# A change to a kernel

A Trainium2 kernel in raw Bass. Each change is traced through the code before it is run; then its result is given, and at the end why.

## The inputs

From the reference program:

~~~python
kernel_name = 'mk_sandwich_d1_jaxref_r2_cee8a8'
~~~

The reference program's inputs, by name, type and shape:

~~~text
L0_attn_x: float32 [16, 1024, 512]
L0_attn_means: float32 [8, 512]
L0_attn_prompt_weight: float32 [16, 512]
L0_attn_x_proj_weight: float32 [64, 512]
L0_attn_dt_projs_weight: float32 [512, 32]
L0_attn_dt_projs_bias: float32 [512]
L0_attn_A_logs: float32 [512, 16]
L0_attn_Ds: float32 [512]
L0_ffn_routing_token: float32 [512]
L0_ffn_light_gamma: float32 [512]
L0_ffn_light_w1: float32 [512, 256]
L0_ffn_light_b1: float32 [256]
L0_ffn_light_w2: float32 [256, 512]
L0_ffn_light_b2: float32 [512]
L0_ffn_heavy_gamma: float32 [512]
L0_ffn_heavy_w1: float32 [512, 2048]
L0_ffn_heavy_b1: float32 [2048]
L0_ffn_heavy_w2: float32 [2048, 512]
L0_ffn_heavy_b2: float32 [512]
~~~

## The kernel

This version passes the check below. Parts that the changes do not touch are left out, as marked.

~~~python
import math
from contextlib import ExitStack
import concourse.bass as bass
from concourse import mybir
P = 128
F32 = mybir.dt.float32
F32R = mybir.dt.float32r
BF16 = mybir.dt.bfloat16
U32 = mybir.dt.uint32
I32 = mybir.dt.int32
ALU = mybir.AluOpType
ACT = mybir.ActivationFunctionType
AX = mybir.AxisListType.X
LN_EPS = 1e-5
NORM_EPS = 1e-12
NUM_HEAVY = 512
# ... lines 17 to 29 stand in the diff
    NJ = NUM_HEAVY // P
# ... lines 31 to 36 stand in the diff
    xl_dram = nc.dram_tensor("residual_and_light", [B * L, 2 * D], F32, kind="Internal").ap()
    x_rows = x.rearrange("b (t p) d -> b p t d", p=P)
    xs_rows = xs_dram.rearrange("(b t p) d -> b p t d", p=P, t=NT)
    ys_rows = ys_dram.rearrange("(b t p) d -> b p t d", p=P, t=NT)
    xl_rows = xl_dram.rearrange("(b t p) d -> b p t d", p=P, t=NT)
    out_flat = out.rearrange("b l d -> (b l) d")
    out_rows = out.rearrange("b (t p) d -> b p t d", p=P)
    def row(view, b):
        return view[bass.ds(b, 1)].rearrange("a p t d -> (a p) t d")
    def at(i, h, per, k):
        return i * (2 * per) + (per * h + k)
    with ExitStack() as ctx:
        def sb(name, shape, dt=F32, c=ctx):
            return c.enter_context(nc.sbuf_tensor(name, shape, dt))
        def sem(name, c=ctx):
            return c.enter_context(nc.semaphore(name))
        gates = sem("gates_passed")
        def gate(eng, signal, value):
            eng.wait_ge(signal, value)
            eng.sem_inc(gates, 1)
        bank = [ctx.enter_context(nc.psum_tensor(f"bank{n}", [P, 512], F32)) for n in range(8)]
        ident = sb("ident", [P, P])
        ones = sb("ones", [P, P])
        positions = sb("positions", [P, (B + 2) * NT], U32)
        bounds = sb("bounds", [K, 2 * B])
        scores = sb("scores", [P, B * NT])
# ... lines 63 to 69 stand in the diff
            means_sb = sb("means_sb", [K, D], c=c)
            means_sq = sb("means_sq", [K, D], c=c)
            mnorm = sb("mnorm", [K, 4], c=c)
            mhalf = sb("mhalf", [K, 1], c=c)
            means_ts = sb("means_ts", [P, ND, K], c=c)
            prompt_ts = sb("prompt_ts", [P, ND, NS], c=c)
            loads = sem("setup_loads", c)
            made = sem("setup_made", c)
            chain = sem("setup_chain", c)
            powered = sem("setup_powered", c)
            product = sem("setup_product", c)
            block = c.enter_context(nc.Block())
            @block.sync
            def _(sp):
                sp.dma_start(means_sb[:, :], means).then_inc(loads, 16)
                sp.dma_start(means_ts[:, :, :], means_t.rearrange("(c p) k -> p c k", p=P)).then_inc(loads, 16)
                sp.dma_start(prompt_ts[:, :, :], prompt_t.rearrange("(c p) n -> p c n", p=P)).then_inc(loads, 16)
            @block.gpsimd
            def _(pool):
                pool.memset(ident[:, :], 0.0).then_inc(made, 1)
                pool.memset(ones[:, :], 1.0).then_inc(made, 1)
                pool.memset(half[:, :], 0.5).then_inc(made, 1)
                pool.memset(neg_half[:, :], -0.5).then_inc(made, 1)
                pool.memset(mhalf[:, :], 0.5).then_inc(made, 1)
# ... lines 94 to 100 stand in the diff
                pool.tensor_tensor(mnorm[:, 1:2], mnorm[:, 0:1], mhalf[:, :], ALU.pow).then_inc(powered, 1)
            @block.vector
            def _(dve):
                dve.wait_ge(loads, 48)
                dve.tensor_tensor(means_sq[:, :], means_sb[:, :], means_sb[:, :], ALU.mult).then_inc(chain, 1)
                dve.wait_ge(chain, 1)
                dve.tensor_reduce(mnorm[:, 0:1], means_sq[:, :], AX, ALU.add).then_inc(chain, 1)
                dve.wait_ge(powered, 1)
                dve.tensor_scalar(mnorm[:, 2:3], mnorm[:, 1:2], NORM_EPS, None, ALU.max).then_inc(chain, 1)
                dve.wait_ge(chain, 3)
                dve.reciprocal(mnorm[:, 3:4], mnorm[:, 2:3]).then_inc(chain, 1)
                dve.wait_ge(chain, 4)
                dve.tensor_scalar(means_sq[:, :], means_sb[:, :], mnorm[:, 3:4], None, ALU.mult).then_inc(chain, 1)
# ... lines 114 to 123 stand in the diff
                                        ident[0:K, 0:K])
                last.then_inc(product, 1)
                for c_ in range(ND):
                    last = pe.matmul(bank[1][0:K, 0:NS], means_ts[:, c_, :], prompt_ts[:, c_, :],
                                     start=(c_ == 0), stop=(c_ == ND - 1))
                last.then_inc(product, 1)
        with ExitStack() as c:
            xa = [sb(f"xa{n}", [P, NT, D], c=c) for n in range(2)]
            xt = [sb(f"xt{n}", [P, ND, P], c=c) for n in range(2)]
            stats = sb("stats", [P, NT, 6], c=c)
            moments = sb("moments", [P, NT, 2], c=c)
            var_eps = sb("var_eps", [P, NT], c=c)
            rstd = sb("rstd", [P, NT], c=c)
            std = sb("std", [P, NT], c=c)
            norm = sb("norm", [P, NT], c=c)
            rnorm = sb("rnorm", [P, NT], c=c)
            cosines = sb("cosines", [P, NT, K], c=c)
            best = sb("best", [P, NT], c=c)
            is_best = sb("is_best", [P, NT, K], c=c)
            candidate = sb("candidate", [P, NT, K], c=c)
            cluster = sb("cluster", [P, NT], c=c)
            cluster_ids = sb("cluster_ids", [P, NT, K], c=c)
            cluster_ids_m = sb("cluster_ids_m", [P, NT, K], c=c)
            ids_i = sb("ids_i", [P, NT, K], I32, c=c)
            onehot = sb("onehot", [P, K, NT], BF16, c=c)
            below = sb("below", [P, NT, K], BF16, c=c)
            upto = sb("upto", [P, NT, K], BF16, c=c)
# ... lines 151 to 155 left out
            before = sb("before", [P, KT], c=c)
# ... lines 157 to 168 left out
            turned = sem("sort_turned", c)
# ... lines 170 to 173 left out
            chain = sem("sort_chain", c)
            targets = sem("sort_targets", c)
            scattered = [sem(f"sort_scattered{n}", c) for n in range(2)]
            turn = bank[0:2]
            cos_ps = bank[2]
            count_ps = bank[3]
# ... lines 180 to 189 left out
            def _(pool):
# ... lines 191 to 194 left out
                pool.iota(ids_i[:, :, :], pattern=[[0, NT], [1, K]], base=0, channel_multiplier=0).then_inc(made, 1)
# ... lines 196 to 200 left out
                pool.tensor_scalar(cluster_ids_m[:, :, :], cluster_ids[:, :, :], -float(K), None,
# ... lines 202 to 214 left out
            def _(act):
                act.sem_inc(turned_sb, 2)
                with act.Fori(0, PAIRS) as i:
                    for h in range(2):
                        for t in range(NT):
                            act.wait_ge(turned, at(i, h, NT, t + 1))
                            act.wait_ge(cos_done, at(i, h, NT, t + 1))
                            act.activation(xt[t % 2][:, :, :].rearrange("p c q -> p (c q)"), turn[t % 2][:, :],
                                           ACT.Copy).then_inc(turned_sb, 1)
            @block.tensor
            def _(pe):
                pe.wait_ge(made, 8)
                pe.sem_inc(cos_done, 2)
                def turn_tile(i, h, t):
                    pe.wait_ge(normed, at(i, h, NT, t + 1))
                    pe.wait_ge(turned_sb, at(i, h, NT, t + 1))
                    for c_ in range(ND):
                        last = pe.transpose(turn[t % 2][:, c_ * P:(c_ + 1) * P], xa[h][:, t, c_ * P:(c_ + 1) * P],
                                            ident[:, :])
                    last.then_inc(turned, 1)
                def cos_tile(i, h, t):
                    pe.wait_ge(turned_sb, at(i, h, NT, t + 3))
                    for c_ in range(ND):
                        last = pe.matmul(cos_ps[:, t * K:(t + 1) * K], xt[t % 2][:, c_, :], mean_dirs[:, c_, :],
                                         start=(c_ == 0), stop=(c_ == ND - 1))
                    last.then_inc(cos_done, 1)
                with pe.Fori(0, PAIRS) as i:
                    for h in range(2):
# ... lines 243 to 251 left out
                        for e, mask in enumerate((below, upto)):
                            for t in range(NT):
                                last = pe.matmul(count_ps[0:K, 2 * KT + e:2 * KT + e + 1], mask[:, t, :],
# ... lines 255 to 257 left out
            def _(dve):
                LINKS = 15
                dve.wait_ge(made, 8)
                with dve.Fori(0, PAIRS) as i:
                    for h in range(2):
                        links = [0]
                        def link(ins):
                            links[0] += 1
                            ins.then_inc(chain, 1)
                            dve.wait_ge(chain, at(i, h, LINKS, links[0]))
# ... lines 268 to 284 left out
                        wide = [P, NT, K]
                        link(dve.tensor_tensor(cosines[:, :, :], cos_ps[:, 0:KT].rearrange("p (t k) -> p t k", k=K),
# ... lines 287 to 290 left out
                        link(dve.scalar_tensor_tensor(out=candidate[:, :, :], in0=is_best[:, :, :], scalar=-float(K),
# ... lines 292 to 305 left out
                        link(dve.tensor_reduce(place_in_seq[:, :], chosen[:, :].rearrange("p (k t) -> p t k", t=NT),
                                               AX, ALU.add))
                        col = (i * 2 + h) * NT
                        dve.tensor_scalar(positions[:, bass.ds(col, NT)], place_in_seq[:, :], first_row[:, :], None,
                                          ALU.add)
                        dve.tensor_scalar(bounds[:, bass.ds((i * 2 + h) * 2, 2)], count_ps[0:K, 2 * KT:2 * KT + 2],
                                          0.0, None, ALU.add)
                        dve.tensor_scalar(target[h][:, :], place_in_seq[:, :], first_row[:, :], None,
                                          ALU.add).then_inc(targets, 1)
                        dve.wait_ge(targets, at(i, h, 1, 1))
                        link(dve.tensor_scalar(first_row[:, :], first_row[:, :], float(L), None, ALU.add))
                        assert links[0] == LINKS, links[0]
        with ExitStack() as c:
            ITEMS = NS * ND
            raw = sb("raw", [P, NT, D], c=c)
            acc = [sb(f"acc{n}", [P, NT, D], c=c) for n in range(2)]
            feat = [sb(f"feat{n}", [P, ND, L], c=c) for n in range(2)]
            delta = [sb(f"delta{n}", [P, ND, L], c=c) for n in range(2)]
            decay = [sb(f"decay{n}", [P, L], c=c) for n in range(2)]
            drive = [sb(f"drive{n}", [P, L], c=c) for n in range(4)]
            states = [sb(f"states{n}", [P, L], c=c) for n in range(2 * ND)]
            b_rows = [sb(f"b_rows{n}", [P, L], c=c) for n in range(2)]
            proj = sb("proj", [P, L], c=c)
            b_parts = [sb(f"b_parts{n}", [P, L], BF16, c=c) for n in range(2)]
            c_cols = [sb(f"c_cols{n}", [P, NT, NS], c=c) for n in range(2)]
# ... lines 331 to 337 stand in the diff
            d_row = sb("d_row", [P, D], c=c)
            select = sb("select", [P, NS, P], BF16, c=c)
            pieces = sb("pieces", [P, 2, 512], c=c)
            soft = [pieces[:, n, :] for n in range(2)]
            in_cluster = pieces[0:K, :, :].rearrange("k m q -> k (m q)")
            stats = sb("y_stats", [P, NT, 6], c=c)
            moments = sb("y_moments", [P, NT, 2], c=c)
            var_eps = sb("y_var_eps", [P, NT], c=c)
            rstd = sb("y_rstd", [P, NT], c=c)
            wloads = sem("scan_weights", c)
            made = sem("scan_consts", c)
            a_made = sem("scan_a", c)
            loaded = sem("scan_loaded", c)
            stored = [sem(f"scan_stored{n}", c) for n in range(2)]
            turned = sem("scan_turned", c)
            turned_out = sem("scan_turned_out", c)
            in_cluster_done = sem("scan_in_cluster", c)
            split = sem("scan_split", c)
            softs = sem("scan_softs", c)
            soft_steps = sem("scan_soft_steps", c)
            deltas = sem("scan_deltas", c)
            driven = sem("scan_feat_times_delta", c)
            skipped = sem("scan_skip", c)
            b_spread = sem("scan_b_spread", c)
# ... lines 362 to 372 left out
            chain = sem("scan_chain", c)
            turn = bank[0:2]
            b_ps = bank[2:4]
            state_ps = bank[4:8]
            BANKS = len(state_ps)
            HALVES = 2 * ND
            T_PROJ, T_C, T_DELTA = NT, NT + 2, NT + 4
            TURNS = NT + 4 + HALVES
            STEPS = [[0, 1], [2, 3], [4, 5], [6, 7], [T_PROJ], [T_PROJ + 1], [T_C, T_C + 1], [T_DELTA, T_DELTA + 1]]\
                + [[T_DELTA + g] for g in range(2, HALVES)]
            NORMALISE_STATE, SPLIT_STATE, SKIP_STATE = 4, 8, 5
            POWER_STATE = 2
            ACT_LAG = 2
            assert len(STEPS) + ACT_LAG <= NS
            block = c.enter_context(nc.Block())
            def all_sequences(eng, main):
                main(0, 0, True, False)
                main(0, 1, False, False)
                with eng.Fori(1, PAIRS - 1) as i:
                    for h in range(2):
                        main(i, h, False, False)
                main(PAIRS - 1, 0, False, False)
                main(PAIRS - 1, 1, False, True)
            @block.sync
# ... lines 397 to 403 stand in the diff
                    (d_row[:, :], ds.partition_broadcast(P)),
                ):
                    sp.dma_start(dst, src, allow_slow_non_contiguous=True).then_inc(wloads, 16)
                def main(i, h, first, last):
                    seq = i * 2 + h
                    if not last:
                        sp.wait_ge(skipped, at(i, h, 1, 1))
                        sp.dma_start(raw[:, :, :], row(xs_rows, i * 2 + (h + 1))).then_inc(loaded, 16)
                    if not first:
                        store(i, h, i * 2 + (h - 1))
                    if last:
                        store(i, h + 1, seq)
                def store(i, h, seq):
                    sp.wait_ge(normed, at(i, h, NT, 0))
                    sp.dma_start(row(ys_rows, seq), acc[(h + 1) % 2][:, :, :]).then_inc(stored[(h + 1) % 2], 16)
                sp.dma_start(raw[:, :, :], row(xs_rows, 0)).then_inc(loaded, 16)
                all_sequences(sp, main)
                for h in range(2):
                    sp.wait_ge(stored[h], 16 * PAIRS)
            @block.gpsimd
            def _(pool):
                pool.memset(select[:, :, :], 0.0).then_inc(made, 1)
                pool.memset(b_parts[0][:, :], 0.0).then_inc(made, 1)
                pool.memset(b_parts[1][:, :], 0.0).then_inc(made, 1)
                pool.iota(states[0][0:K, :].bitcast(I32), pattern=[[1, L]], base=0, channel_multiplier=0).then_inc(made, 1)
                pool.wait_ge(made, 4)
                pool.tensor_copy(places[:, :], states[0][0:K, :].bitcast(I32)).then_inc(made, 1)
                for part in range(3):
                    pool.affine_select(out=select[:, :, :], in_=select[:, :, :], compare_op=ALU.not_equal, fill=1.0,
                                       base=-32 * part, pattern=[[-1, NS], [0, P]],
                                       channel_multiplier=1).then_inc(made, 1)
                    pool.wait_ge(made, 6 + part)
                pool.sem_inc(drives, 2 * ND)
                def power(i, h):
                    pool.wait_ge(var_done, at(i, h, 1, 0))
                    pool.tensor_tensor(rstd[:, :], var_eps[:, :], neg_half[:, :], ALU.pow).then_inc(pow_done, 1)
                def main(i, h, first, last):
                    for n in range(NS):
                        pool.wait_ge(b_ready, at(i, h, NS, n + 2))
                        for c_ in range(ND):
                            g = n * ND + c_
                            if n == 0:
                                pool.wait_ge(driven, at(i, h, ND, c_ + 1))
                            pool.wait_ge(scans, at(i, h, ITEMS, g + 1))
                            pool.tensor_tensor(drive[g % 4][:, :], feat[h][:, c_, :], b_rows[n % 2][:, :],
                                               ALU.mult).then_inc(drives, 1)
                        if n == POWER_STATE and not first:
                            power(i, h)
                    if last:
                        power(i, h + 1)
                all_sequences(pool, main)
# ... lines 455 to 461 stand in the diff
                act.activation(flat_a, flat_a, ACT.Copy, scale=-1.0).then_inc(a_made, 1)
                act.wait_ge(a_made, 2)
                act.sem_inc(turned_out, 2)
                act.sem_inc(b_ready, 1)
                def spread(i, h, n):
                    act.wait_ge(b_spread, at(i, h, NS, n + 1))
                    act.wait_ge(drives, at(i, h, ITEMS, ND * (n + 1)))
                    for m in range(2):
                        last = act.activation(b_rows[n % 2][:, m * 512:(m + 1) * 512], b_ps[m][:, :], ACT.Copy)
                    last.then_inc(b_ready, 1)
                def item(i, h, k):
                    ps = turn[k % 2]
                    act.wait_ge(turned, at(i, h, TURNS, k + 1))
                    if k < T_PROJ:
                        act.activation(feat[h % 2][:, :, k * P:(k + 1) * P],
                                       ps[:, :].rearrange("p (c q) -> p c q", c=ND), ACT.Copy).then_inc(turned_out, 1)
                    elif k < T_C:
                        m = k - T_PROJ
# ... lines 480 to 487 stand in the diff
                        act.wait_ge(deltas, at(i, h, HALVES, g + 1))
                        act.activation(soft[g % 2], ps[:, :], ACT.Abs,
                                       bias=bias[:, c_:c_ + 1]).then_inc(soft_steps, 1)
                        act.activation(delta[h % 2][:, c_, m * 512:(m + 1) * 512], ps[:, :], ACT.Relu,
                                       bias=bias[:, c_:c_ + 1]).then_inc(turned_out, 1)
                        act.wait_ge(soft_steps, at(i, h, 2 * HALVES, 2 * g + 1))
                        act.activation(soft[g % 2], soft[g % 2], ACT.Exp, scale=-1.0).then_inc(soft_steps, 1)
                        act.wait_ge(soft_steps, at(i, h, 2 * HALVES, 2 * g + 2))
                        act.activation(soft[g % 2], soft[g % 2], ACT.Ln, bias=one_bias[:, :])\
                           .then_inc(softs, 1)
                def main(i, h, first, last):
                    for n in range(NS):
                        for c_ in range(ND):
                            g = n * ND + c_
                            if n == 0:
                                act.wait_ge(deltas, at(i, h, HALVES, 2 * c_ + 2) + 2)
                            act.wait_ge(scans, at(i, h, ITEMS, g + 3))
                            act.activation(decay[g % 2][:, :], delta[h][:, c_, :], ACT.Exp,
                                           scale=a_neg[:, c_, n:n + 1]).then_inc(decays, 1)
                            if c_ == 1 and (n + 1 < NS or not last):
                                spread(i, h, n + 1)
                            if c_ == 1 and not last and 0 <= n - ACT_LAG < len(STEPS):
                                for k in STEPS[n - ACT_LAG]:
                                    item(i, h + 1, k)
                for k in range(TURNS):
                    item(0, 0, k)
                spread(0, 0, 0)
                all_sequences(act, main)
# ... lines 516 to 522 stand in the diff
                    if n % NS == 0:
                        pe.wait_ge(split, at(i, h + n // NS, 5, 5))
                    for m in range(2):
                        last = pe.matmul(b_ps[m][:, :], select[:, n % NS, :],
                                         b_parts[(h + n // NS) % 2][:, m * 512:(m + 1) * 512], start=True, stop=True)
                    last.then_inc(b_spread, 1)
                def item(i, h, k):
                    ps = turn[k % 2]
                    if k == 0:
                        pe.wait_ge(loaded, at(i, h, 16, 16))
                    pe.wait_ge(turned_out, at(i, h, TURNS, k + 1))
                    if k < T_PROJ:
                        for c_ in range(ND):
                            last = pe.transpose(ps[:, c_ * P:(c_ + 1) * P], raw[:, k, c_ * P:(c_ + 1) * P], ident[:, :])
                    elif k < T_C:
# ... lines 538 to 554 stand in the diff
                        pe.wait_ge(turned_out, at(i, h, TURNS, T_C) + 2)
                        last = pe.matmul(ps[:, :], wdt[DT_ROW:DT_ROW + R, c_ * P:(c_ + 1) * P],
                                         proj[DT_ROW:DT_ROW + R, m * 512:(m + 1) * 512], start=True, stop=True)
                    last.then_inc(turned, 1)
                def main(i, h, first, last):
                    for n in range(NS):
                        pe.wait_ge(scans, at(i, h, ITEMS, ND * (n + 1) + 4))
                        for t in range(NT):
                            pe.wait_ge(added, at(i, h, NS * NT, n * NT + t + 1))
                            for c_ in range(ND):
                                end = pe.transpose(state_ps[t % BANKS][:, c_ * P:(c_ + 1) * P],
                                                   states[(n % 2) * ND + c_][:, t * P:(t + 1) * P], ident[:, :])
                            end.then_inc(states_turned, 1)
                            if t == BANKS - 1:
                                if n + 2 < NS or not last:
                                    spread(i, h, n + 2)
                        if not last and n < len(STEPS):
                            for k in STEPS[n]:
                                item(i, h + 1, k)
                for k in range(TURNS):
                    item(0, 0, k)
                for n in range(2):
                    spread(0, 0, n)
                all_sequences(pe, main)
# ... lines 579 to 585 stand in the diff
                def clusters(i, h):
                    dve.tensor_scalar(bound[:, :], bounds[:, bass.ds((i * 2 + h) * 2, 2)], 0.0, None,
                                      ALU.add).then_inc(chain, 1)
                    dve.wait_ge(chain, at(i, h, 2, 1))
                    dve.tensor_scalar(in_cluster, places[:, :], bound[:, 0:1], None, ALU.is_ge).then_inc(chain, 1)
                    dve.wait_ge(chain, at(i, h, 2, 2))
                    dve.scalar_tensor_tensor(out=in_cluster, in0=places[:, :], scalar=bound[:, 1:2],
                                             in1=in_cluster, op0=ALU.is_lt, op1=ALU.mult)\
                       .then_inc(in_cluster_done, 1)
                def split_b(i, h):
# ... lines 596 to 601 stand in the diff
                           .then_inc(split, 1)
                        dve.wait_ge(split, at(i, h, 5, n + 1))
                        dve.tensor_copy(parts[0:rows, :], proj[0:rows, :]).then_inc(split, 1)
                def step_size(i, h, g):
                    c_, m = g // 2, g % 2
                    dve.wait_ge(softs, at(i, h, HALVES, g + 1))
                    piece = delta[h % 2][:, c_, m * 512:(m + 1) * 512]
                    dve.tensor_tensor(piece, piece, soft[g % 2], ALU.add).then_inc(deltas, 1)
                    if m:
                        dve.wait_ge(turned, at(i, h, TURNS, T_DELTA))
                        dve.wait_ge(deltas, at(i, h, HALVES, g + 1) + 2)
                        dve.tensor_tensor(feat[h % 2][:, c_, :], feat[h % 2][:, c_, :], delta[h % 2][:, c_, :],
                                          ALU.mult).then_inc(driven, 1)
                def skip(i, h, wait_stored):
                    dve.wait_ge(turned, at(i, h, TURNS, T_PROJ))
                    if wait_stored:
                        dve.wait_ge(stored[h % 2], i * 16 + 16 * (h // 2))
                    dve.tensor_tensor(acc[h % 2][:, :, :], raw[:, :, :],
                                      d_row[:, :].unsqueeze(1).to_broadcast([P, NT, D]), ALU.mult).then_inc(skipped, 1)
                def scan(i, h, n, c_):
                    g = n * ND + c_
                    if c_ == 0:
                        dve.wait_ge(states_turned, at(i, h, NS * NT, (n + 1) * NT))
                    dve.wait_ge(decays, at(i, h, ITEMS, g + 1))
                    dve.wait_ge(drives, at(i, h, ITEMS, g + 1 + 2 * ND))
                    dve.tensor_tensor_scan(states[(n % 2) * ND + c_][:, :], decay[g % 2][:, :],
                                           drive[g % 4][:, :], 0.0, ALU.mult, ALU.add).then_inc(scans, 1)
                def add(i, h, n, c_):
                    if c_ == 0:
                        if n == 0:
                            dve.wait_ge(skipped, at(i, h, 1, 1))
                        else:
                            dve.wait_ge(added, at(i, h, NS * NT, n * NT + BANKS))
                    for t in range(c_ * NT // ND, (c_ + 1) * NT // ND):
                        dve.wait_ge(states_turned, at(i, h, NS * NT, n * NT + t + 1 + 2 * NT))
                        dve.scalar_tensor_tensor(out=acc[h % 2][:, t, :], in0=state_ps[t % BANKS][:, :],
                                                 scalar=c_cols[h % 2][:, t, n:n + 1], in1=acc[h % 2][:, t, :],
                                                 op0=ALU.mult, op1=ALU.add).then_inc(added, 1)
                def norm_stats(i, h):
                    mine = acc[(h + 1) % 2]
                    dve.wait_ge(added, at(i, h, NS * NT, BANKS))
# ... lines 643 to 655 left out
                def main(i, h, first, last):
                    for c_ in range(ND):
                        scan(i, h, 0, c_)
                        if not first:
                            add(i, h - 1, NS - 1, c_)
                    if not first:
                        norm_stats(i, h)
                    for n in range(1, NS):
# ... lines 664 to 668 left out
                        if not last:
# ... lines 670 to 674 left out
                            if 0 <= k < len(STEPS) and STEPS[k][0] >= T_DELTA:
                                for item in STEPS[k]:
                                    step_size(i, h + 1, item - T_DELTA)
                            if n == SKIP_STATE:
                                skip(i, h + 1, not first)
                    if last:
                        for c_ in range(ND):
                            add(i, h, NS - 1, c_)
# ... lines 683 to 690 left out
        with ExitStack() as c:
# ... lines 692 to 715 left out
            wloads = sem("light_weights", c)
# ... lines 717 to 729 left out
            turned = sem("light_turned", c)
# ... lines 731 to 738 left out
            chain = sem("light_chain", c)
            turn = bank[0:2]
            hid = bank[2:4]
            lout = bank[4:6]
            score_ps = bank[6]
# ... lines 744 to 746 left out
            def _(sp):
# ... lines 748 to 754 left out
                ):
                    sp.dma_start(dst, src, allow_slow_non_contiguous=True).then_inc(wloads, 16)
# ... lines 757 to 799 left out
            def _(act):
                act.sem_inc(turned_sb, 2)
                act.sem_inc(hidden_sb, 2)
                act.wait_ge(wloads, 96)
                with act.Fori(0, PAIRS) as i:
                    for h in range(2):
                        for g in range(G):
                            for q in range(4):
                                t = 4 * g + q
                                act.wait_ge(turned, at(i, h, NT, t + 1))
                                if q == 0:
                                    act.wait_ge(scored, at(i, h, G, g + 1))
                                act.activation(xt[g % 2][:, :, q * P:(q + 1) * P],
                                               turn[t % 2][:, :].rearrange("p (c q) -> p c q", c=ND),
                                               ACT.Copy).then_inc(turned_sb, 1)
# ... lines 815 to 821 left out
            def _(pe):
# ... lines 823 to 825 left out
                with pe.Fori(0, PAIRS) as i:
                    for h in range(2):
                        for g in range(G):
                            for t in range(4 * g, 4 * g + 4):
                                pe.wait_ge(normed, at(i, h, NT, t + 1))
                                pe.wait_ge(turned_sb, at(i, h, NT, t + 1))
                                for c_ in range(ND):
                                    last = pe.transpose(turn[t % 2][:, c_ * P:(c_ + 1) * P],
                                                        normed_x[:, t, c_ * P:(c_ + 1) * P], ident[:, :])
                                last.then_inc(turned, 1)
# ... lines 836 to 857 left out
            def _(dve):
                LINKS = 3
                dve.sem_inc(light_sb, 2)
                dve.wait_ge(wloads, 96)
# ... lines 862 to 867 left out
                with dve.Fori(0, PAIRS) as i:
                    for h in range(2):
                        links = [0]
                        def link(ins):
                            links[0] += 1
                            ins.then_inc(chain, 1)
                            dve.wait_ge(chain, at(i, h, LINKS, links[0]))
# ... lines 875 to 911 left out
                        dve.tensor_tensor(scores[:, bass.ds((i * 2 + h) * NT, NT)], score_ps[:, 0:NT], norm[:, :],
                                          ALU.mult)
                        dve.tensor_scalar(index[h][:, :], positions[:, bass.ds((i * 2 + (2 + h)) * NT, NT)], 0.0,
# ... lines 915 to 926 left out
        with ExitStack() as c:
            same = sb("same", [P, NT * B], c=c)
            prior = sb("prior", [P, NT * B], c=c)
# ... lines 930 to 961 left out
            chain = sem("route_chain", c)
# ... lines 963 to 1000 left out
            def _(act):
                act.preload_act_table_set("natural_log_exp_and_others")
                with act.Fori(0, DESCENT_STEPS - 1) as j:
# ... lines 1004 to 1007 left out
                    act.activation(log_sum[:, :], bank[1][:, 0:1], ACT.Ln).then_inc(logs, 1)
# ... lines 1009 to 1011 left out
            def _(pe):
                pe.wait_ge(made, 12)
                pe.transpose(bank[0][:, 0:P], scores[:, :], ident[:, :]).then_inc(pe_done, 1)
                pe.wait_ge(chain, 2)
                pe.transpose(bank[0][0:1, 0:P], top[:, :], ident[:, :]).then_inc(pe_done, 1)
                pe.wait_ge(chain, 4)
                pe.matmul(bank[0][:, 0:1], top_row[:, :, :].rearrange("p b t -> p (b t)"), ones[0:1, 0:1],
                          start=True, stop=True).then_inc(pe_done, 1)
                with pe.Fori(0, DESCENT_STEPS - 1) as j:
                    pe.wait_ge(expds, j + 1)
                    pe.matmul(bank[1][:, 0:1], same[:, :], part[:, :], start=True, stop=True).then_inc(sums, 1)
                with pe.Fori(0, 31) as j:
                    pe.wait_ge(counts, j + 1)
                    pe.matmul(bank[2][:, 0:1], same[:, :], count[:, 0:1], start=True, stop=True).then_inc(totals, 1)
                pe.wait_ge(counts, 33)
                pe.matmul(bank[2][:, 2:3], same[:, :], count[:, 0:1], start=True, stop=True)
                pe.matmul(bank[2][:, 3:4], prior[:, :], count[:, 1:2], start=True, stop=True).then_inc(pe_done, 1)
                pe.wait_ge(counts, 34)
                pe.matmul(bank[2][:, 4:5], prior[:, :], count[:, 0:1], start=True, stop=True).then_inc(pe_done, 1)
                pe.wait_ge(caps, DESCENT_STEPS + 1)
                pe.transpose(bank[3][:, 0:P], slot[:, :], ident[:, :])
                pe.transpose(bank[3][:, P:2 * P], straight[:, :], ident[:, :]).then_inc(pe_done, 1)
                pe.wait_ge(caps, DESCENT_STEPS + 2)
                for b in range(B):
                    pe.wait_ge(taken, NT * (b + 1))
                    for j in range(NJ):
                        for t in range(NT):
                            last = pe.matmul(bank[4 + j][:, 2 * b:2 * b + 2],
# ... lines 1040 to 1043 left out
            def _(dve):
                links = [0]
                def link(ins):
                    links[0] += 1
                    ins.then_inc(chain, 1)
                    dve.wait_ge(chain, links[0])
                dve.wait_ge(made, 12)
                dve.wait_ge(pe_done, 1)
                link(dve.tensor_copy(s_rows[:, :], bank[0][:, 0:P]))
                link(dve.tensor_reduce(top[:, :], s_rows[:, :], AX, ALU.max))
                dve.wait_ge(pe_done, 2)
                link(dve.tensor_reduce(top_seq[:, :], bank[0][0:1, 0:P].rearrange("p (b t) -> p b t", t=NT), AX, ALU.max))
# ... lines 1056 to 1058 left out
                dve.tensor_copy(top_all[:, :], bank[0][:, 0:1]).then_inc(caps, 1)
# ... lines 1060 to 1071 left out
                with dve.Fori(0, 31) as j:
# ... lines 1073 to 1077 left out
                    dve.tensor_scalar(keep[:, :], bank[2][:, 0:1], float(NUM_HEAVY), -1.0, ALU.is_lt, ALU.mult)\
# ... lines 1079 to 1093 left out
                link(dve.tensor_scalar(room[:, :], bank[2][:, 2:3], -1.0, float(NUM_HEAVY), ALU.mult, ALU.add))
                link(dve.tensor_tensor(room[:, :], room[:, :], bank[2][:, 3:4], ALU.subtract))
# ... lines 1096 to 1101 left out
                link(dve.tensor_scalar(slot[:, :], slot[:, :], bank[2][:, 4:5], None, ALU.add))
# ... lines 1103 to 1108 left out
                link(dve.tensor_copy(slot_t[:, :], bank[3][:, 0:P]))
                dve.tensor_copy(tagged[:, :, 1], bank[3][:, P:2 * P]).then_inc(caps, 1)
# ... lines 1111 to 1118 left out
                for j in range(NJ):
                    pairs = bank[4 + j][:, 0:2 * B].rearrange("p (b e) -> p b e", e=2)
                    dve.tensor_copy(listed[:, 0:B * NJ].rearrange("p (b j) -> p b j", j=NJ)[:, :, j], pairs[:, :, 0])
                    dve.tensor_copy(weights[:, :].rearrange("p (b j) -> p b j", j=NJ)[:, :, j], pairs[:, :, 1])
        with ExitStack() as c:
# ... lines 1124 to 1166 left out
            turned = sem("heavy_turned", c)
# ... lines 1168 to 1181 left out
            chain = sem("heavy_chain", c)
            turn = bank[0:2]
            hid = bank[2:4]
            outs = bank[4:8]
# ... lines 1186 to 1189 left out
            for hi, lo in ((w1_hi, w1_lo), (w2_hi, w2_lo)):
                for m in range(2):
                    k = hi.shape[1] // 2
# ... lines 1193 to 1203 left out
            def _(sp):
# ... lines 1205 to 1211 left out
                for s in range(W_STAGES):
# ... lines 1213 to 1215 left out
                    k = view.shape[1] // 2
# ... lines 1217 to 1253 left out
            def _(act):
                act.wait_ge(small, 48)
                for s in range(W_STAGES):
                    act.wait_ge(staged[s % 2], 16 * (s // 2) + 16)
                    if s < 2:
                        for m in range(ND // 2):
                            piece = halves[s][:, m * FH * P:(m + 1) * FH * P]
                            c_ = s * (ND // 2) + m
                            act.activation(piece, piece, ACT.Copy, scale=gamma[:, c_:c_ + 1]).then_inc(folded, 1)
                        act.wait_ge(folded, (s + 1) * (ND // 2))
                    act.activation(w_parts[s][0], halves[s % 2], ACT.Copy).then_inc(w_hi, 1)
                def turn_hi(i, h, j):
                    act.wait_ge(turned, at(i, h, NJ, j + 1))
                    act.activation(xt_hi[:, :, j * P:(j + 1) * P], turn[j % 2][:, :].rearrange("p (c q) -> p c q", c=ND),
                                   ACT.Copy).then_inc(turned_hi, 1)
                def main(i, h, first, last):
                    for f in range(FH):
# ... lines 1271 to 1276 left out
                        act.activation(hidden_hi[f % 2][:, :], hidden[f % 2][:, :], ACT.Copy).then_inc(his, 1)
# ... lines 1278 to 1285 left out
            def _(pe):
                def product(ps, lhs, rhs, steps):
                    count = 0
                    for a, b in steps:
                        for x_, y_ in ((0, 0), (0, 1), (1, 0)):
                            count += 1
                            last = pe.matmul(ps, a[x_], b[y_], start=lhs and count == 1,
                                             stop=rhs and count == 3 * len(steps))
                    return last
                def turn_tile(i, h, j):
                    pe.wait_ge(normed, at(i, h, NJ, j + 1))
                    pe.wait_ge(turned_lo, at(i, h, NJ, j + 1))
                    for c_ in range(ND):
                        last = pe.transpose(turn[j % 2][:, c_ * P:(c_ + 1) * P],
                                            normed_x[:, j, c_ * P:(c_ + 1) * P], ident[:, :])
                    last.then_inc(turned, 1)
# ... lines 1302 to 1334 left out
            def _(dve):
                def index(i, h):
                    dve.tensor_scalar(rows[h % 2][:, :], listed[:, bass.ds((i * 2 + h) * NJ, NJ)], 0.0, None,
# ... lines 1338 to 1348 left out
                def prepare(i, h):
                    mine = both[h % 2]
                    links = [0]
                    def link(ins):
                        links[0] += 1
                        ins.then_inc(chain, 1)
                        dve.wait_ge(chain, at(i, h, 4, links[0]))
# ... lines 1356 to 1365 left out
                    link(dve.tensor_scalar(weight[h % 2][:, :], weights[:, bass.ds((i * 2 + h) * NJ, NJ)], 0.0, None,
# ... lines 1367 to 1428 left out
                        mix(i, h + 1)
                        stats_out(i, h + 1)
                        finish(i, h + 1)
                dve.sem_inc(turned_lo, 2)
                dve.sem_inc(los, 2)
                dve.sem_inc(mixed, NJ)
                index(0, 0)
                for s in range(W_STAGES):
                    dve.wait_ge(w_hi, s + 1)
                    dve.tensor_tensor(w_parts[s][1], halves[s % 2], w_parts[s][0], ALU.subtract).then_inc(w_lo, 1)
                stats_in(0, 0)
                prepare(0, 0)
                for j in range(NJ):
                    turn_lo(0, 0, j)
                all_sequences(dve, main)
def kernel(**inputs):
    import numpy as np
    import concourse.bacc as bacc
    from concourse.bass_utils import run_bass_kernel_spmd as run
    g = {k: np.asarray(v) for k, v in inputs.items()}
    x = g["L0_attn_x"]
    rank = g["L0_attn_dt_projs_weight"].shape[1]
    states = g["L0_attn_A_logs"].shape[1]
    proj = g["L0_attn_x_proj_weight"].T
# ... lines 1453 to 1462 stand in the diff
    }
    for side in ("light", "heavy"):
        for part in ("gamma", "w1", "b1", "w2", "b2"):
            arrays[f"{side[0]}_{part}"] = g[f"L0_ffn_{side}_{part}"]
    arrays = {k: np.ascontiguousarray(v) for k, v in arrays.items()}
    nc = bacc.Bacc("TRN2", target_bir_lowering=False, num_devices=1)
    args = {k: nc.dram_tensor(f"in_{k}", v.shape, mybir.dt.from_np(v.dtype), kind="ExternalInput").ap()
            for k, v in arrays.items()}
    out = nc.dram_tensor("out", x.shape, F32, kind="ExternalOutput").ap()
    build(nc, out=out, **args)
    result = run(nc, [{f"in_{k}": v for k, v in arrays.items()}], core_ids=[0])
    return result.results[0]["out"]
~~~

## The check

Each version is built for the chip and then run in the instruction-level simulator with its race detector on. The run must end, and the outputs must be finite and agree with the reference within bounds. A version can fail by a data race, a semaphore race, a deadlock, NaN or inf, wrong values, a read of memory that it has not written, or a refusal by the build. The simulator fills memory that was never written with NaN and refuses most reads of bytes that still belong to an earlier tile.

## Change 1, to the kernel above

~~~diff
--- before.py
+++ after.py
@@ -17,13 +17,13 @@
 DESCENT_STEPS = 50
 EFFECTIVE_K = 576.0
 LOG_K = 6.356107660695891
-def build(nc, x, means, means_t, prompt_t, w_x, w_c, w_dt_t, dt_bias, a_logs, ds,
+def build(nc, x, means, means_t, prompt_t, w_x, w_dt_t, dt_bias, a_logs, ds,
           routing, l_gamma, l_w1, l_b1, l_w2, l_b2, h_gamma, h_w1, h_b1, h_w2, h_b2, out):
     B, L, D = x.shape
     NT = L // P
     ND = D // P
     K = means.shape[0]
-    NS = w_c.shape[1]
+    NS = a_logs.shape[1]
     R = w_dt_t.shape[0]
     FL = l_w1.shape[1] // P
     FH = h_w1.shape[1] // P
@@ -31,6 +31,7 @@
     PAIRS = B // 2
     KT = K * NT
     DT_ROW = 3 * 32
+    C_ROW = 2 * 32 + NS
     SQRT_D = float(D) ** 0.5
     xs_dram = nc.dram_tensor("sorted_rows", [B * L, D], F32, kind="Internal").ap()
     ys_dram = nc.dram_tensor("sorted_outputs", [B * L, D], F32, kind="Internal").ap()
@@ -63,7 +64,7 @@
         half = sb("half", [P, NT])
         neg_half = sb("neg_half", [P, NT])
         mean_dirs = sb("mean_dirs", [P, ND, K])
-        cluster_c = sb("cluster_c", [K, NS])
+        cluster_c = sb("cluster_c", [K, P])
         zero_bias = sb("zero_bias", [P, 1])
         one_bias = sb("one_bias", [P, 1])
         with ExitStack() as c:
@@ -94,7 +95,8 @@
                 pool.memset(positions[:, :], 0).then_inc(made, 1)
                 pool.memset(zero_bias[:, :], 0.0).then_inc(made, 1)
                 pool.memset(one_bias[:, :], 1.0).then_inc(made, 1)
-                pool.wait_ge(made, 8)
+                pool.memset(cluster_c[:, :], 0.0).then_inc(made, 1)
+                pool.wait_ge(made, 9)
                 pool.affine_select(out=ident[:, :], in_=ident[:, :], compare_op=ALU.not_equal, fill=1.0,
                                    base=0, pattern=[[-1, P]], channel_multiplier=1).then_inc(made, 1)
                 pool.wait_ge(chain, 2)
@@ -114,10 +116,10 @@
                 dve.wait_ge(product, 1)
                 dve.tensor_copy(mean_dirs[:, :, :].rearrange("p c k -> p (c k)"), bank[0][:, 0:ND * K]).then_inc(chain, 1)
                 dve.wait_ge(product, 2)
-                dve.tensor_copy(cluster_c[:, :], bank[1][0:K, 0:NS]).then_inc(chain, 1)
+                dve.tensor_copy(cluster_c[:, C_ROW:C_ROW + NS], bank[1][0:K, 0:NS]).then_inc(chain, 1)
             @block.tensor
             def _(pe):
-                pe.wait_ge(made, 9)
+                pe.wait_ge(made, 10)
                 pe.wait_ge(chain, 5)
                 for c_ in range(ND):
                     last = pe.transpose(bank[0][:, c_ * K:(c_ + 1) * K], means_sq[:, c_ * P:(c_ + 1) * P],
@@ -331,7 +333,6 @@
             places = sb("places", [K, L], c=c)
             bound = sb("bound", [K, 2], c=c)
             wx = sb("wx", [P, ND, P], c=c)
-            wc = sb("wc", [P, ND, NS], c=c)
             wdt = sb("wdt", [P, D], c=c)
             bias = sb("bias", [P, ND], c=c)
             a_neg = sb("a_neg", [P, ND, NS], c=c)
@@ -397,7 +398,6 @@
             def _(sp):
                 for dst, src in (
                     (wx[:, :, :], w_x.rearrange("(c p) m -> p c m", p=P)),
-                    (wc[:, :, :], w_c.rearrange("(c p) m -> p c m", p=P)),
                     (wdt[DT_ROW:DT_ROW + R, :], w_dt_t),
                     (bias[:, :], dt_bias.rearrange("(c p) -> p c", p=P)),
                     (a_neg[:, :, :], a_logs.rearrange("(c p) n -> p c n", p=P)),
@@ -455,7 +455,7 @@
             @block.scalar
             def _(act):
                 act.preload_act_table_set("natural_log_exp_and_others")
-                act.wait_ge(wloads, 96)
+                act.wait_ge(wloads, 80)
                 flat_a = a_neg[:, :, :].rearrange("p c n -> p (c n)")
                 act.activation(flat_a, flat_a, ACT.Exp).then_inc(a_made, 1)
                 act.wait_ge(a_made, 1)
@@ -480,8 +480,9 @@
                         act.activation(proj[:, m * 512:(m + 1) * 512], ps[:, :], ACT.Copy).then_inc(turned_out, 1)
                     elif k < T_DELTA:
                         m = (k - T_C) * (NT // 2)
-                        act.activation(c_cols[h % 2][:, m:m + NT // 2, :].rearrange("p t n -> p (t n)"),
-                                       ps[:, 0:NT // 2 * NS], ACT.Copy).then_inc(turned_out, 1)
+                        act.activation(c_cols[h % 2][:, m:m + NT // 2, :],
+                                       ps[:, :].rearrange("p (t q) -> p t q", q=P)[:, :, C_ROW:C_ROW + NS],
+                                       ACT.Copy).then_inc(turned_out, 1)
                     else:
                         g = k - T_DELTA
                         c_, m = g // 2, g % 2
@@ -516,7 +517,7 @@
             @block.tensor
             def _(pe):
                 pe.wait_ge(made, 8)
-                pe.wait_ge(wloads, 96)
+                pe.wait_ge(wloads, 80)
                 pe.sem_inc(states_turned, 2 * NT)
                 def spread(i, h, n):
                     pe.wait_ge(b_ready, at(i, h, NS, n + 1))
@@ -538,17 +539,16 @@
                         m = k - T_PROJ
                         pe.wait_ge(turned_out, at(i, h, TURNS, T_PROJ) + 2)
                         for c_ in range(ND):
-                            last = pe.matmul(ps[:, :], wx[:, c_, :], feat[h % 2][:, c_, m * 512:(m + 1) * 512],
-                                             start=(c_ == 0), stop=(c_ == ND - 1))
+                            pe.matmul(ps[:, :], wx[:, c_, :], feat[h % 2][:, c_, m * 512:(m + 1) * 512],
+                                      start=(c_ == 0), stop=False)
+                        pe.wait_ge(in_cluster_done, at(i, h, 1, 1))
+                        last = pe.matmul(ps[:, :], cluster_c[:, :], in_cluster[:, m * 512:(m + 1) * 512],
+                                         start=False, stop=True)
                     elif k < T_DELTA:
-                        pe.wait_ge(in_cluster_done, at(i, h, 1, 1))
+                        pe.wait_ge(turned_out, at(i, h, TURNS, T_C) + 2)
                         for q in range(NT // 2):
                             t = (k - T_C) * (NT // 2) + q
-                            for c_ in range(ND):
-                                pe.matmul(ps[:, q * NS:(q + 1) * NS], feat[h % 2][:, c_, t * P:(t + 1) * P],
-                                          wc[:, c_, :], start=(c_ == 0), stop=False)
-                            last = pe.matmul(ps[:, q * NS:(q + 1) * NS], in_cluster[:, t * P:(t + 1) * P],
-                                             cluster_c[:, :], start=False, stop=True)
+                            last = pe.transpose(ps[:, q * P:(q + 1) * P], proj[:, t * P:(t + 1) * P], ident[:, :])
                     else:
                         g = k - T_DELTA
                         c_, m = g // 2, g % 2
@@ -579,7 +579,7 @@
             @block.vector
             def _(dve):
                 dve.wait_ge(made, 8)
-                dve.wait_ge(wloads, 96)
+                dve.wait_ge(wloads, 80)
                 dve.sem_inc(deltas, 2)
                 dve.sem_inc(scans, 4)
                 dve.sem_inc(added, BANKS)
@@ -596,6 +596,7 @@
                     parts = b_parts[h % 2]
                     dve.wait_ge(turned_out, at(i, h, TURNS, T_C) + 2)
                     dve.tensor_copy(parts[0:96, :], proj[0:96, :]).then_inc(split, 1)
+                    dve.wait_ge(turned, at(i, h, TURNS, T_DELTA))
                     for n, rows in ((1, 64), (3, 32)):
                         dve.wait_ge(split, at(i, h, 5, n))
                         dve.tensor_tensor(proj[0:rows, :], proj[0:rows, :], parts[0:rows, :], ALU.subtract)\
@@ -1453,10 +1454,11 @@
     w_x = np.zeros((proj.shape[0], P), proj.dtype)
     for n in range(3):
         w_x[:, 32 * n:32 * n + states] = proj[:, rank:rank + states]
+    w_x[:, 64 + states:64 + 2 * states] = proj[:, rank + states:]
     w_x[:, 96:96 + rank] = proj[:, :rank]
     arrays = {
         "x": x, "means": g["L0_attn_means"], "means_t": g["L0_attn_means"].T,
-        "prompt_t": g["L0_attn_prompt_weight"].T, "w_x": w_x, "w_c": proj[:, rank + states:],
+        "prompt_t": g["L0_attn_prompt_weight"].T, "w_x": w_x,
         "w_dt_t": g["L0_attn_dt_projs_weight"].T, "dt_bias": g["L0_attn_dt_projs_bias"],
         "a_logs": g["L0_attn_A_logs"], "ds": g["L0_attn_Ds"],
         "routing": g["L0_ffn_routing_token"],
~~~

### Trace

1. Hunks in order.
 - `build` loses `w_c`; `NS = a_logs.shape[1]`; new `C_ROW = 2 * 32 + NS`.
 - `cluster_c` grows from [K, NS] to [K, P], gains a Pool memset, and `made` waits go 8→9 and 9→10. The DVE copy targets columns C_ROW to C_ROW+NS.
 - `wc`, its DMA and one 16 of `wloads` go; three waits go 96→80.
 - ACT's C item reads a strided `ps` view.
 - PE's T_PROJ items gain a `cluster_c` × `in_cluster` matmul and the `in_cluster_done` wait. The T_C items become transposes of `proj` behind a `turned_out` wait.
 - `split_b` gains a `turned` wait.
 - The host puts the C weights into `w_x` columns 64+states onward.

2. Sizes. `turn` banks have 512 columns, viewed with c=ND and q=128, so ND=4 and D=512. Two 512-column halves make L=1024, so NT=8. `STEPS` has 8+6=14 entries and 14+2 <= NS; NS=16 fits the 32-row slots. Then C_ROW=80, DT_ROW=96, T_PROJ=8, T_C=10, T_DELTA=12, TURNS=20.

3. Do the rows of `proj` collide? B sits at columns 0–15, 32–47 and 64–79, C at 80–95, dt from 96. `proj[:, rank + states:]` is 16 wide and fits 80:96. Slot 2's spare columns took it, disjointly.

4. Does C leak into B? `split_b` copies rows 0:96, so `b_parts` rows 80–95 now hold C. `select` is one only where p = 32*part + n, with n<16, so those rows weigh zero. C is finite, and the spread is unchanged.

5. Setup counts. Pool memsets ident, ones, half, neg_half, mhalf, positions, zero_bias, one_bias: 8. With `cluster_c` that is 9, and `affine_select` makes 10. PE waits for 10. DVE's partial write of `cluster_c` waits `product` 2, which follows PE's `made` 10, so the memset has landed. Columns outside 80:96 hold zeros, not NaN.

6. `wloads`: wx, wdt, bias, a_neg, d_row give 5×16=80. ACT, PE and DVE all wait 80; the light block's 96 belongs to another semaphore. No printed line still names `wc` or `w_c`, and the host dictionary drops its key too.

7. New matmul operands: `cluster_c` [K,128], `in_cluster` [K,512], output [128,512], all fp32 in SBUF with PSUM output, one full bank. Only c_=0 has start=True and the fifth matmul has stop=True. The wait between them puts no other write into that bank, so the group accumulates as the Trainium skill's page on PSUM describes. `feat` is still unscaled: `step_size` multiplies it only after `turned` reaches T_DELTA=12, past T_PROJ.

8. Transposes: `ps[:, q*128:(q+1)*128]`, q=0..3, t=0..3 for k=10 and 4..7 for k=11. All 128 rows of `proj` are written by ACT's full-height copy; w_x's zero columns give zeros. ACT views `ps` as [P,4,128], takes 80:96 and writes [P,4,16] into `c_cols`: shapes match, 32-bit elements.

9. Is `proj` ready? `turned_out` starts at 2; waiting T_C+2=12 means items 0..9 are copied, both halves included. Item 11's ordinary wait, k+1=12, is the same value.

10. Does `split_b` overwrite `proj` before the transposes read it? The subtract touches rows 0:64, which the transposes stream. The added wait is `turned` >= 12, meaning items 0..11 completed, and it stands before the subtract. The earlier `tensor_copy` only reads. T_DELTA's matmuls read rows 96 on. The next sequence's ACT write to `proj` waits for a later `turned`, behind PE's in-order matmuls. No race.

11. Does the stronger PE wait close a cycle? For the next sequence, PE reaches items 10, 11 at n=6 and needs ACT's item 9, at ACT n=7 after c_=1.
 - ACT there needs scans 7*4+1+3=32, less the initial 4: 28, through n=6. Scan 6 needs the states of n=4 turned, already done.
 - ACT's `spread(8)` needs PE's spread(8), issued at PE n=6, t=3, before the items. Pool's 28 drives need earlier scans and ACT's spreads through 6, issued before.
 - PE's t=4..7 at n=6 need the first adds of n=6, which DVE issues during n=7 if its hidden loop alternates scan and add as the n=0 loop does; scan (7,1) needs decay 29, already issued before the items.
 
 So ACT's item 9 runs and PE proceeds. DVE's split, intended for n=8 by SPLIT_STATE, waits on PE's n=6 items, which do not need DVE n=8.

12. `in_cluster_done` is now needed at PE n=4 rather than n=6. Where is `clusters` called? That line is left out. With PE held in n=4's items, states of n=4 are already turned, so DVE passes scan 6 and add 4 but not add 5. A call at DVE n<=5 suffices; a later one would hang. In the prologue, `clusters(0, 0)` must precede any DVE wait beyond item 7; those lines are hidden too. Nothing printed shows either order violated, so this stays a risk and not a finding.

13. `in_cluster` shares `pieces` with `soft`. ACT's `Abs` writes `soft` only after `turned` of a T_DELTA item, and PE runs that after T_PROJ. The reads moved earlier, so the distance grew.

14. Bank reuse: item k waits item k-2's copy through `turned_out`. For k=10 the bank is turn[0], last read by item 8, done. ACT reading `ps` for item 10 while PE writes item 11 uses turn[1]; T_DELTA reuses turn[0] after `turned_out` 13, which is item 10's copy.

15. Space in the scan block, bytes per partition: raw 16384, acc 32768, feat 32768, delta 32768, decay 8192, drive 16384, states 32768, b_rows 8192, proj 4096, b_parts 4096, c_cols 1024, places 4096, wx, wdt, d_row 6144, select 4096, pieces 4096: 207872. Small tiles add about 600. Printed globals with B=16 add about 3000, and hidden ones are unknown. That is about 211500 of about 212,800. The net change is +448-256=192, which fits what is visible. Other blocks gain 448; most of their totals cannot be formed.

16. Forecast: a pass. The riskiest new access is the `proj` transpose against the in-place subtract, closed by `dve.wait_ge(turned, at(i, h, TURNS, T_DELTA))`. The residual risks are a hang if the hidden `clusters` call comes too late, then the tight SBUF space.

Verdict before the run: it passes the check (chance of passing: 83 in 100).

### Result

The version passed the check.

## Why change 1 passed

A near version failed with a data race:

~~~text
RaceCondition: Single-core race (core 0)
WRITE(proj) without proper synchronization with prior op READ(proj) which is PE instruction #1363, but this WRITE is only synchronized with PE instructions through #1362.
Prior Instruction I-4472 :  PE Matmult wait:S[scan_turned_out]>=12 out=[dt.float32@bank0_set:[[512, 128], [1, 128]]] in=[dt.float32@ident_set:[[128, 128], [1, 128]], dt.float32@proj_set:[[1024, 128], [1, 128]]] start_tensor_calc=True stop_tensor_calc=True is_transpose=True tile_size=(128, 128) tile_position=(0, 0) 
[cut]
~~~

From that version to this one:

~~~diff
--- before.py
+++ after.py
@@ -597,4 +597,5 @@
                     dve.wait_ge(turned_out, at(i, h, TURNS, T_C) + 2)
                     dve.tensor_copy(parts[0:96, :], proj[0:96, :]).then_inc(split, 1)
+                    dve.wait_ge(turned, at(i, h, TURNS, T_DELTA))
                     for n, rows in ((1, 64), (3, 32)):
                         dve.wait_ge(split, at(i, h, 5, n))
~~~

The riskiest place is `proj`, which the change gives a new reader on PE. Item 10 now runs `pe.transpose(ps[:, q * P:(q + 1) * P], proj[:, t * P:(t + 1) * P], ident[:, :])` over all 128 partitions, while `split_b` subtracts in place on rows 0:64 and then 0:32.

Both sides waited on the same event. PE waits for `turned_out` at `T_C` + 2 = 12, and so does DVE; 12 says only that ACT has copied items 0 to 9. It orders neither after the other.

The near version lacks `dve.wait_ge(turned, at(i, h, TURNS, T_DELTA))`. Its message reports a `WRITE(proj)` against a PE read waiting `S[scan_turned_out]>=12` with output in `bank0`, synchronized only through #1362 while the read is #1363. The writer is not named; likely it is the first subtract, since the one added line stands just before it. `bank0` fits item 10.

The line waits for 12 increments of `turned`. Items 0 to 11 each raise it on their last PE instruction, so both rounds of transposes are finished. That follows from the code, with the PSUM page of the Trainium skill on engine-attached increments.

The overlapped rows reach columns 0 to 63 of each 128-column block of `ps`, while ACT takes 80 to 95, so wrong values from that race are doubtful (not run).

On a chip. No chip run of this version is shown, and a pass in the simulator leaves that open.

The trace in hindsight. The forecast was right. Step 10 decided it: it asked whether the subtract could overtake the transposes, and closed that with the added `turned` wait, the very line whose absence fails in the near version.

One statement in step 12 is false, without effect on the forecast. Step 11 rested on a hidden DVE loop taken to alternate scan and add. Step 12 rested on the unseen call of `clusters`; its "passes scan 6" is false: with PE held at n=4, PE's `spread(7)` is not issued, so ACT stops at n=6 after decay 25 and DVE gets no further than scan (6,1), or scan (6,0) under step 11's alternation, where `add` of state 5 blocks. Its bound of n<=5 stands either way. Step 15 could not see every global buffer.

The result settles these doubts: the hidden calls come early enough for the moved `in_cluster_done` wait, and the space fits.

To carry over. When a change adds a reader on one engine to a buffer that another engine updates in place, check that the update waits for the new reader's completion; a shared wait on the buffer's producer orders neither one after the other.
